# A change to a kernel

A Trainium2 kernel in Tile for eight cores. Each change is traced through the code before it is run; then its result is given, and at the end why.

## The inputs

From the reference program:

~~~python
kernel_name = 'mk_adj_preln_d1_adj_r2_415518'
_drawn_inputs = setup_float32
def setup_float32(seed: int=0):
    np.random.seed(seed)
    _w = jnp.asarray
    def _rec_inputs():
        import jax
        import jax.numpy as jnp
        _gk = jax.random.key(0)
        x = -0.0005207 + 1.001 * jax.random.normal(jax.random.fold_in(_gk, 1), (8192, 256), jnp.float32)
        _a = jax.random.bernoulli(jax.random.fold_in(_gk, 2), 0.000976562, (8192, 8192))
        _a = jnp.logical_or(_a, jnp.eye(8192, dtype=bool))
        _af = _a.astype(jnp.float32)
        _af = _af * jax.random.uniform(jax.random.fold_in(_gk, 3), (8192, 8192), jnp.float32, 0.05, 1)
        adj = _af
        return (x, adj)
    x, adj = _rec_inputs()
    def _L0_gnn_setup():
        import jax, jax.numpy as jnp
        import numpy as np
        N = 2048
        IN_F = 256
        OUT_F = 256
        key = jax.random.key(0)
        k1, k2, k3, k4 = jax.random.split(key, 4)
        x = jax.random.normal(k1, (N, IN_F), dtype=jnp.float32)
        adj = jax.random.uniform(k2, (N, N), dtype=jnp.float32)
        bound = 1.0 / np.sqrt(IN_F)
        W = jax.random.uniform(k3, (OUT_F, IN_F), minval=-bound, maxval=bound, dtype=jnp.float32)
        b = jax.random.uniform(k4, (OUT_F,), minval=-bound, maxval=bound, dtype=jnp.float32)
        return {'x': x, 'adj': adj, 'W': W, 'b': b}
    _L0_gnn_all = _L0_gnn_setup()
    _L0_gnn_in = {k: v for k, v in _L0_gnn_all.items() if k in ('W', 'b')}
    del _L0_gnn_all
    return {'x': x, 'adj': adj, 'L0_gnn_W': _L0_gnn_in['W'], 'L0_gnn_b': _L0_gnn_in['b']}
def setup_float32(seed=0):
    import zlib
    import numpy as np
    out = dict(_drawn_inputs(seed))
    spreads = {}
    factors = {}
    for name, (base, spread) in spreads.items():
        noise = np.random.default_rng([zlib.crc32(name.encode()), seed]).standard_normal(out[name].shape)
        drawn = base * np.exp(spread * noise) if base else spread * noise
        out[name] = jnp.asarray(drawn.astype(out[name].dtype))
    for name, factor in factors.items():
        out[name] = (out[name] * factor).astype(out[name].dtype)
    return out
def setup_inputs():
    return {k: jnp.asarray(v).astype(jnp.bfloat16) for k, v in setup_float32(0).items()}
~~~

## The kernel

This version passes the check below.

~~~python
import concourse.tile as tile
from concourse import mybir
from concourse.libnrt import (
    CoreAddress,
    get_dma_mask_from_physical,
    logical_to_physical_core_id,
)
from concourse.masks import make_identity
BF = mybir.dt.bfloat16
F32 = mybir.dt.float32
U32 = mybir.dt.uint32
ACT = mybir.ActivationFunctionType
ALU = mybir.AluOpType
ENG = mybir.EngineType
GROUP = [list(range(8))]
EPS = 1e-5
STEPS = 8
BUDGET = [0, 16, 32, 48, 56, 56, 56, 36]
def input_shard_spec():
    eight = ("core_a", "core_b", "hbm")
    return {"x": (eight, None), "adj": (eight, None)}
def route_to_rank0(arm):
    logical = arm.logical - arm.logical % 8
    phys = logical_to_physical_core_id(logical, arm.node_id_4)
    to = CoreAddress.from_physical(phys)
    return to.pnc, to.rid, get_dma_mask_from_physical(arm.pa.phys, phys)
def kernel(tc, ins, outs):
    nc = tc.nc
    x, adj, W, b = ins["x"], ins["adj"], ins["L0_gnn_W"], ins["L0_gnn_b"]
    out = outs[0]
    adj_v = adj.rearrange("(m bb x e) (c a w) -> bb e a x m c w", m=4, bb=4, x=32, e=2, c=8, a=4)
    x_v = x.rearrange("(m bb x e) f -> m x bb (e f)", m=4, bb=4, x=32, e=2)
    out_v = out.rearrange("(c m bb x e) f -> bb e m x c f", c=8, m=4, bb=4, x=32, e=2)
    with (
        tc.sbuf_pool(name="const", bufs=1) as cp,
        tc.sbuf_pool(name="work", bufs=2) as wp,
        tc.sbuf_pool(name="stage", bufs=2) as sp,
        tc.sbuf_pool(name="tpool", bufs=20) as tp,
        tc.psum_pool(name="acc", bufs=1) as pacc,
        tc.psum_pool(name="pmisc", bufs=1) as pm,
    ):
        ident = cp.tile([128, 128], BF, name="ident")
        identf = cp.tile([128, 128], F32, name="identf")
        ind = cp.tile([128, 4, 32], F32, name="ind")
        qmask = cp.tile([128, 4], F32, name="qmask")
        wsb = cp.tile([128, 2, 256], BF, name="wsb")
        wT = cp.tile([128, 2, 256], BF, name="wT")
        bsb = cp.tile([128, 256], BF, name="bsb")
        xt = cp.tile([128, STEPS, 256], BF, name="xt")
        xb = cp.tile([128, STEPS, 256], F32, name="xb")
        dcol = cp.tile([128, STEPS], F32, name="dcol")
        st = cp.tile([128, STEPS, 6], F32, name="st")
        mv = cp.tile([128, STEPS, 2], F32, name="mv")
        rstd = cp.tile([128, STEPS], F32, name="rstd")
        nmr = cp.tile([128, STEPS], F32, name="nmr")
        mhalf = cp.tile([128, STEPS], F32, name="mhalf")
        G = [cp.tile([128, 8, 256], BF, name=f"G{k}") for k in range(STEPS)]
        R = [cp.tile([128, 8, 256], BF, name=f"R{k}") for k in range(STEPS)]
        po = [pacc.tile([128, 2, 256], F32, name=f"po{i}") for i in range(4)]
        stage, T, todo, started = {}, {}, [], set()
        left = {i: 64 for i in range(STEPS)}
        hT, hw = {}, {}
        def load(k, ms=range(4)):
            if k not in stage:
                stage[k] = sp.tile([128, 4, 8, 256], BF, name="A")
            src = adj_v[k // 2, k % 2]
            for m in ms:
                for a in range(4):
                    nc.sync.dma_start(out=stage[k][32 * a : 32 * a + 32, m], in_=src[a][:, m])
        def norm_a(k):
            h = wp.tile([128, 256], BF, name="h")
            nc.scalar.activation(
                h[:], xt[:, k, :], ACT.Relu, bias=nmr[:, k : k + 1], scale=rstd[:, k : k + 1]
            )
            ph = pm.tile([128, 2, 128], BF, name="pt", bufs=2)
            for fh in range(2):
                nc.tensor.transpose(ph[:, fh, :], h[:, 128 * fh : 128 * fh + 128], ident[:])
            hT[k] = wp.tile([128, 2, 128], BF, name="hT")
            nc.vector.tensor_copy(hT[k][:], ph[:])
        def norm_b(k):
            hw[k] = pm.tile([128, 256], F32, name="pw")
            for fh in range(2):
                nc.tensor.matmul(
                    hw[k][:], lhsT=hT[k][:, fh, :], rhs=wT[:, fh, :], start=(fh == 0), stop=(fh == 1)
                )
        def pe_block(i, s, c):
            bb, e = s // 2, s % 2
            bank, half = i // 2, i % 2
            left[i] -= 1
            lhsT = T[i, bb][:].bitcast(BF).rearrange("p c m (x e) -> p c e (m x)", e=2)
            nc.tensor.matmul(
                po[bank][:, half, :],
                lhsT=lhsT[:, c, e, :],
                rhs=G[s][:, c, :],
                start=bank not in started,
                stop=left[i] == 0,
                skip_group_check=True,
            )
            started.add(bank)
        def run(n):
            for _ in range(min(n, len(todo))):
                pe_block(*todo.pop(0))
        order = tc.manual_schedule(engines={ENG.PE, ENG.SP, ENG.DVE, ENG.Activation})
        with (
            tc.collective(
                replica_groups=GROUP, shared_outs=[t[:] for t in G + R], sems=2 * STEPS
            ) as cc,
            order,
        ):
            load(0, [0])
            for m in range(4):
                nc.sync.dma_start(
                    out=xt[32 * m : 32 * m + 32].rearrange("p (bb e) f -> p bb (e f)", e=2), in_=x_v[m]
                )
            nc.sync.dma_start(out=wsb[:], in_=W.rearrange("(h p) f -> p h f", p=128))
            load(0, [1, 2, 3])
            nc.sync.dma_start(out=bsb[:], in_=b[:].partition_broadcast(128))
            nc.gpsimd.memset(mhalf[:], -0.5)
            make_identity(nc, ident[:])
            make_identity(nc, identf[:])
            nc.vector.reduce_sum(
                ind[:, 0, :], identf[:].rearrange("p (a y) -> p y a", a=4), axis=mybir.AxisListType.X
            )
            for a in range(1, 4):
                nc.vector.tensor_copy(ind[:, a, :], ind[:, 0, :])
            nc.vector.reduce_sum(
                qmask[:], identf[:].rearrange("p (a y) -> p a y", a=4), axis=mybir.AxisListType.X
            )
            for k in range(STEPS):
                nc.vector.bn_stats(st[:, k, :], xt[:, k, :])
                nc.vector.bn_aggr(mv[:, k, :], st[:, k, :])
                if k in (0, STEPS - 1):
                    s = slice(0, 1) if k == 0 else slice(1, STEPS)
                    n = s.stop - s.start
                    nc.vector.tensor_scalar(rstd[:, s], mv[:, s, 1], EPS, None, op0=ALU.add)
                    nc.gpsimd.tensor_tensor(
                        out=rstd[:, s], in0=rstd[:, s], in1=mhalf[:, :n], op=ALU.pow
                    )
            for s in (slice(0, 1), slice(1, STEPS)):
                nc.vector.scalar_tensor_tensor(
                    out=nmr[:, s], in0=mv[:, s, 0], scalar=-1.0, in1=rstd[:, s],
                    op0=ALU.mult, op1=ALU.mult,
                )
            for fh in range(2):
                pw = pm.tile([128, 2, 128], BF, name="pt", bufs=2)
                for oh in range(2):
                    nc.tensor.transpose(pw[:, oh, :], wsb[:, oh, 128 * fh : 128 * fh + 128], ident[:])
                nc.scalar.copy(wT[:, fh, :], pw[:].rearrange("p a c -> p (a c)"))
            for k in range(STEPS):
                A = stage.pop(k)
                flat = A[:].rearrange("p m c w -> p m (c w)")
                if k + 1 < STEPS:
                    load(k + 1)
                rs = wp.tile([128, 4], F32, name="rs")
                if k == 0:
                    nc.scalar.activation(
                        flat[:, 0], flat[:, 0], ACT.Copy, accum_out=rs[:, 0:1]
                    )
                norm_a(k)
                for m in range(1 if k == 0 else 0, 3):
                    nc.scalar.activation(
                        flat[:, m], flat[:, m], ACT.Copy, accum_out=rs[:, m : m + 1]
                    )
                norm_b(k)
                nc.gpsimd.tensor_tensor(out=xb[:, k, :], in0=xt[:, k, :], in1=bsb[:], op=ALU.add)
                nc.vector.tensor_scalar(
                    flat[:, 3], flat[:, 3], 1.0, 0.0, op0=ALU.mult, op1=ALU.add,
                    accum_out=rs[:, 3:4],
                )
                pd = pm.tile([128, 4], F32, name="pd")
                nc.tensor.matmul(
                    pd[:], lhsT=ind[:].rearrange("p a y -> p (a y)"), rhs=rs[:], start=True, stop=True
                )
                Au = A[:].rearrange("p m c w -> p (m c w)").bitcast(U32).rearrange(
                    "p (m c bb x) -> p m c bb x", m=4, c=8, bb=4
                )
                def flip(bb):
                    t = tp.tile([128, 8, 4, 32], U32, name="T")
                    T[k, bb] = t
                    nc.vector.transpose(
                        out=t[:].rearrange("p c m x -> p m c x"), in_=Au[:, :, :, bb, :]
                    )
                flip(0)
                deg = wp.tile([128, 1], F32, name="deg")
                dj = wp.tile([128, 4], F32, name="dj")
                nc.vector.scalar_tensor_tensor(
                    out=dj[:], in0=pd[:], scalar=1.0, in1=qmask[:], op0=ALU.add, op1=ALU.mult,
                    accum_out=deg[:],
                )
                d = dcol[:, k : k + 1]
                nc.gpsimd.tensor_tensor(out=d, in0=deg[:], in1=mhalf[:, 0:1], op=ALU.pow)
                flip(1)
                g = wp.tile([128, 256], BF, name="g", bufs=3)
                nc.vector.tensor_scalar(g[:], hw[k][:], d, None, op0=ALU.mult)
                cc.remote_dma_broadcast_einops(
                    G[k][:], g[:], remote_sem=cc.sems[k], repeat="R p f -> S p R f"
                )
                cc.wait_inc(cc.sems[k], 16, acquire=[G[k][:]])
                flip(2)
                flip(3)
                nc.vector.scalar_tensor_tensor(
                    out=xb[:, k, :], in0=g[:], scalar=d, in1=xb[:, k, :], op0=ALU.mult, op1=ALU.add
                )
                if k > 0:
                    todo += [(i, k - 1, c) for i in range(k) for c in range(8)]
                    todo += [(k, s, c) for s in range(k) for c in range(8)]
                    todo.sort()
                run(BUDGET[k])
            todo += [(i, STEPS - 1, c) for i in range(STEPS) for c in range(8)]
            todo.sort()
            for i in range(STEPS):
                while todo and todo[0][0] == i:
                    pe_block(*todo.pop(0))
                nc.vector.scalar_tensor_tensor(
                    out=R[i][:, 0, :], in0=po[i // 2][:, i % 2, :], scalar=dcol[:, i : i + 1],
                    in1=xb[:, i, :], op0=ALU.mult, op1=ALU.add,
                )
            for arm in tc.SwitchCoreId([ENG.Pool, ENG.SP]):
                rank = arm.logical % 8
                pid, rid, mask = route_to_rank0(arm)
                for i in range(STEPS):
                    sem = cc.sems[STEPS + i]
                    if rank:
                        cc.remote_dma(
                            R[i][:, rank, :], R[i][:, 0, :], remote_sem=sem,
                            pid=pid, routing_id=rid, dma_engine_mask=mask,
                        )
                        continue
                    cc.wait_inc(sem, 3 * 16 + 4 * 8, acquire=[R[i][:, 1:, :]])
                    for m in range(4):
                        nc.sync.dma_start(
                            out=out_v[i // 2, i % 2, m], in_=R[i][32 * m : 32 * m + 32]
                        )
~~~

## The check

Each version is built for the chip and then run in the instruction-level simulator with its race detector on. The run must end, and the outputs must be finite and agree with the reference within bounds. A version can fail by a data race, a semaphore race, a deadlock, NaN or inf, wrong values, a read of memory that it has not written, or a refusal by the build. The simulator fills memory that was never written with NaN and refuses most reads of bytes that still belong to an earlier tile. Tile gives a tile its slot at its first write; tiles of one tag take their slots in the order in which the code first writes them, while other ready work may be reordered; a deadlock over slots is found when the kernel is built.

## Change 1, to the kernel above

~~~diff
--- before.py
+++ after.py
@@ -15,7 +15,7 @@
 GROUP = [list(range(8))]
 EPS = 1e-5
 STEPS = 8
-BUDGET = [0, 16, 32, 48, 56, 56, 56, 36]
+BUDGET = [0, 8, 24, 40, 44, 52, 52, 52, 32]
 def input_shard_spec():
     eight = ("core_a", "core_b", "hbm")
     return {"x": (eight, None), "adj": (eight, None)}
@@ -34,15 +34,15 @@
     with (
         tc.sbuf_pool(name="const", bufs=1) as cp,
         tc.sbuf_pool(name="work", bufs=2) as wp,
-        tc.sbuf_pool(name="stage", bufs=2) as sp,
+        tc.sbuf_pool(name="stage", bufs=5) as sp,
         tc.sbuf_pool(name="tpool", bufs=20) as tp,
         tc.psum_pool(name="acc", bufs=1) as pacc,
         tc.psum_pool(name="pmisc", bufs=1) as pm,
     ):
         ident = cp.tile([128, 128], BF, name="ident")
         identf = cp.tile([128, 128], F32, name="identf")
-        ind = cp.tile([128, 4, 32], F32, name="ind")
-        qmask = cp.tile([128, 4], F32, name="qmask")
+        ind = cp.tile([128, 32], F32, name="ind")
+        ones = cp.tile([1, 128], F32, name="ones")
         wsb = cp.tile([128, 2, 256], BF, name="wsb")
         wT = cp.tile([128, 2, 256], BF, name="wT")
         bsb = cp.tile([128, 256], BF, name="bsb")
@@ -57,28 +57,43 @@
         G = [cp.tile([128, 8, 256], BF, name=f"G{k}") for k in range(STEPS)]
         R = [cp.tile([128, 8, 256], BF, name=f"R{k}") for k in range(STEPS)]
         po = [pacc.tile([128, 2, 256], F32, name=f"po{i}") for i in range(4)]
+        junk = R[STEPS - 1][:].rearrange("p r f -> p (r f)")
         stage, T, todo, started = {}, {}, [], set()
         left = {i: 64 for i in range(STEPS)}
-        hT, hw = {}, {}
-        def load(k, ms=range(4)):
-            if k not in stage:
-                stage[k] = sp.tile([128, 4, 8, 256], BF, name="A")
+        h, hT, hw, rs, g = {}, {}, {}, {}, {}
+        def load(k, halves=(0, 1)):
             src = adj_v[k // 2, k % 2]
-            for m in ms:
-                for a in range(4):
-                    nc.sync.dma_start(out=stage[k][32 * a : 32 * a + 32, m], in_=src[a][:, m])
-        def norm_a(k):
-            h = wp.tile([128, 256], BF, name="h")
+            for mh in halves:
+                stage[k, mh] = sp.tile([128, 2, 8, 256], BF, name="A")
+                for m in range(2):
+                    for a in range(4):
+                        nc.sync.dma_start(
+                            out=stage[k, mh][32 * a : 32 * a + 32, m], in_=src[a][:, 2 * mh + m]
+                        )
+        def stats(k):
+            nc.vector.bn_stats(st[:, k, :], xt[:, k, :])
+            nc.vector.bn_aggr(mv[:, k, :], st[:, k, :])
+        def inv_std(lo, hi):
+            s = slice(lo, hi)
+            nc.vector.tensor_scalar(rstd[:, s], mv[:, s, 1], EPS, None, op0=ALU.add)
+            nc.gpsimd.tensor_tensor(out=rstd[:, s], in0=rstd[:, s], in1=mhalf[:, s], op=ALU.pow)
+            nc.vector.scalar_tensor_tensor(
+                out=nmr[:, s], in0=mv[:, s, 0], scalar=-1.0, in1=rstd[:, s],
+                op0=ALU.mult, op1=ALU.mult,
+            )
+        def norm_h(k):
+            h[k] = wp.tile([128, 256], BF, name="h")
             nc.scalar.activation(
-                h[:], xt[:, k, :], ACT.Relu, bias=nmr[:, k : k + 1], scale=rstd[:, k : k + 1]
-            )
-            ph = pm.tile([128, 2, 128], BF, name="pt", bufs=2)
+                h[k][:], xt[:, k, :], ACT.Relu, bias=nmr[:, k : k + 1], scale=rstd[:, k : k + 1]
+            )
+        def norm_t(k, eng):
+            ph = pm.tile([128, 2, 128], BF, name="pt")
             for fh in range(2):
-                nc.tensor.transpose(ph[:, fh, :], h[:, 128 * fh : 128 * fh + 128], ident[:])
+                nc.tensor.transpose(ph[:, fh, :], h[k][:, 128 * fh : 128 * fh + 128], ident[:])
             hT[k] = wp.tile([128, 2, 128], BF, name="hT")
-            nc.vector.tensor_copy(hT[k][:], ph[:])
-        def norm_b(k):
-            hw[k] = pm.tile([128, 256], F32, name="pw")
+            eng.tensor_copy(hT[k][:], ph[:])
+        def norm_w(k):
+            hw[k] = pm.tile([128, 256], F32, name="pw", bufs=2)
             for fh in range(2):
                 nc.tensor.matmul(
                     hw[k][:], lhsT=hT[k][:, fh, :], rhs=wT[:, fh, :], start=(fh == 0), stop=(fh == 1)
@@ -100,112 +115,120 @@
         def run(n):
             for _ in range(min(n, len(todo))):
                 pe_block(*todo.pop(0))
-        order = tc.manual_schedule(engines={ENG.PE, ENG.SP, ENG.DVE, ENG.Activation})
+        def act_sum(k, m):
+            src = stage[k, m // 2][:, m % 2].rearrange("p c w -> p (c w)")
+            nc.scalar.activation(junk, src, ACT.Copy, accum_out=rs[k][:, m : m + 1])
+        def dve_sum(k, m):
+            src = stage[k, m // 2][:, m % 2].rearrange("p c w -> p (c w)")
+            nc.vector.tensor_scalar(
+                src, src, 1.0, 0.0, op0=ALU.mult, op1=ALU.add, accum_out=rs[k][:, m : m + 1]
+            )
+        def flip(k, mh, bb):
+            if mh == 0:
+                T[k, bb] = tp.tile([128, 8, 4, 32], U32, name="T")
+            src = stage[k, mh][:].rearrange("p m c w -> p (m c w)").bitcast(U32).rearrange(
+                "p (m c bb x) -> p m c bb x", m=2, c=8, bb=4
+            )
+            nc.vector.transpose(
+                out=T[k, bb][:].rearrange("p c m x -> p m c x")[:, 2 * mh : 2 * mh + 2],
+                in_=src[:, :, :, bb, :],
+            )
+        order = tc.manual_schedule(
+            engines={ENG.PE, ENG.SP, ENG.DVE, ENG.Activation, ENG.Pool}
+        )
         with (
             tc.collective(
                 replica_groups=GROUP, shared_outs=[t[:] for t in G + R], sems=2 * STEPS
             ) as cc,
             order,
         ):
-            load(0, [0])
             for m in range(4):
                 nc.sync.dma_start(
                     out=xt[32 * m : 32 * m + 32].rearrange("p (bb e) f -> p bb (e f)", e=2), in_=x_v[m]
                 )
             nc.sync.dma_start(out=wsb[:], in_=W.rearrange("(h p) f -> p h f", p=128))
-            load(0, [1, 2, 3])
+            load(0)
             nc.sync.dma_start(out=bsb[:], in_=b[:].partition_broadcast(128))
             nc.gpsimd.memset(mhalf[:], -0.5)
+            nc.gpsimd.memset(ones[:], 1.0)
+            warm = wp.tile([128, 1], F32, name="warm", bufs=1)
+            nc.scalar.activation(warm[:], mhalf[:, 0:1], ACT.Relu)
             make_identity(nc, ident[:])
-            make_identity(nc, identf[:])
+            nc.vector.tensor_copy(identf[:], ident[:])
             nc.vector.reduce_sum(
-                ind[:, 0, :], identf[:].rearrange("p (a y) -> p y a", a=4), axis=mybir.AxisListType.X
-            )
-            for a in range(1, 4):
-                nc.vector.tensor_copy(ind[:, a, :], ind[:, 0, :])
-            nc.vector.reduce_sum(
-                qmask[:], identf[:].rearrange("p (a y) -> p a y", a=4), axis=mybir.AxisListType.X
-            )
-            for k in range(STEPS):
-                nc.vector.bn_stats(st[:, k, :], xt[:, k, :])
-                nc.vector.bn_aggr(mv[:, k, :], st[:, k, :])
-                if k in (0, STEPS - 1):
-                    s = slice(0, 1) if k == 0 else slice(1, STEPS)
-                    n = s.stop - s.start
-                    nc.vector.tensor_scalar(rstd[:, s], mv[:, s, 1], EPS, None, op0=ALU.add)
-                    nc.gpsimd.tensor_tensor(
-                        out=rstd[:, s], in0=rstd[:, s], in1=mhalf[:, :n], op=ALU.pow
-                    )
-            for s in (slice(0, 1), slice(1, STEPS)):
-                nc.vector.scalar_tensor_tensor(
-                    out=nmr[:, s], in0=mv[:, s, 0], scalar=-1.0, in1=rstd[:, s],
-                    op0=ALU.mult, op1=ALU.mult,
-                )
+                ind[:], identf[:].rearrange("p (a y) -> p y a", a=4), axis=mybir.AxisListType.X
+            )
+            stats(0)
+            inv_std(0, 1)
+            for k in range(1, STEPS):
+                stats(k)
+            inv_std(1, STEPS)
+            norm_h(0)
             for fh in range(2):
-                pw = pm.tile([128, 2, 128], BF, name="pt", bufs=2)
+                pw = pm.tile([128, 2, 128], BF, name="pt")
                 for oh in range(2):
                     nc.tensor.transpose(pw[:, oh, :], wsb[:, oh, 128 * fh : 128 * fh + 128], ident[:])
                 nc.scalar.copy(wT[:, fh, :], pw[:].rearrange("p a c -> p (a c)"))
+            norm_t(0, nc.gpsimd)
+            norm_w(0)
             for k in range(STEPS):
-                A = stage.pop(k)
-                flat = A[:].rearrange("p m c w -> p m (c w)")
                 if k + 1 < STEPS:
                     load(k + 1)
-                rs = wp.tile([128, 4], F32, name="rs")
+                rs[k] = wp.tile([128, 4], F32, name="rs")
+                act_sum(k, 0)
+                for bb in range(4):
+                    flip(k, 0, bb)
+                act_sum(k, 1)
+                act_sum(k, 2)
+                if k > 0:
+                    nc.vector.scalar_tensor_tensor(
+                        out=xb[:, k - 1, :], in0=g[k - 1][:], scalar=dcol[:, k - 1 : k],
+                        in1=xb[:, k - 1, :], op0=ALU.mult, op1=ALU.add,
+                    )
+                dve_sum(k, 3)
+                n = BUDGET[k]
                 if k == 0:
-                    nc.scalar.activation(
-                        flat[:, 0], flat[:, 0], ACT.Copy, accum_out=rs[:, 0:1]
+                    norm_h(1)
+                run(n // 2)
+                if k + 1 < STEPS:
+                    norm_t(k + 1, nc.gpsimd)
+                run(n // 4)
+                if k + 1 < STEPS:
+                    norm_w(k + 1)
+                run(n - n // 2 - n // 4)
+                pd = pm.tile([128, 1], F32, name="pd")
+                nc.tensor.matmul(
+                    pd[:], lhsT=ones[:], rhs=ones[:, 0:1], start=True, stop=False, skip_group_check=True
+                )
+                for m in range(4):
+                    nc.tensor.matmul(
+                        pd[32 * m : 32 * m + 32], lhsT=ind[:], rhs=rs[k][:, m : m + 1],
+                        start=False, stop=True, skip_group_check=True, tile_position=(0, 32 * m),
                     )
-                norm_a(k)
-                for m in range(1 if k == 0 else 0, 3):
-                    nc.scalar.activation(
-                        flat[:, m], flat[:, m], ACT.Copy, accum_out=rs[:, m : m + 1]
-                    )
-                norm_b(k)
+                for bb in range(4):
+                    flip(k, 1, bb)
+                d = dcol[:, k : k + 1]
+                nc.gpsimd.tensor_tensor(out=d, in0=pd[:], in1=mhalf[:, 0:1], op=ALU.pow)
+                g[k] = wp.tile([128, 256], BF, name="g", bufs=3)
+                nc.scalar.activation(g[k][:], hw[k][:], ACT.Copy, scale=d)
+                cc.remote_dma_broadcast_einops(
+                    G[k][:], g[k][:], remote_sem=cc.sems[k], repeat="R p f -> S p R f"
+                )
+                cc.wait_inc(cc.sems[k], 16, acquire=[G[k][:]])
                 nc.gpsimd.tensor_tensor(out=xb[:, k, :], in0=xt[:, k, :], in1=bsb[:], op=ALU.add)
-                nc.vector.tensor_scalar(
-                    flat[:, 3], flat[:, 3], 1.0, 0.0, op0=ALU.mult, op1=ALU.add,
-                    accum_out=rs[:, 3:4],
-                )
-                pd = pm.tile([128, 4], F32, name="pd")
-                nc.tensor.matmul(
-                    pd[:], lhsT=ind[:].rearrange("p a y -> p (a y)"), rhs=rs[:], start=True, stop=True
-                )
-                Au = A[:].rearrange("p m c w -> p (m c w)").bitcast(U32).rearrange(
-                    "p (m c bb x) -> p m c bb x", m=4, c=8, bb=4
-                )
-                def flip(bb):
-                    t = tp.tile([128, 8, 4, 32], U32, name="T")
-                    T[k, bb] = t
-                    nc.vector.transpose(
-                        out=t[:].rearrange("p c m x -> p m c x"), in_=Au[:, :, :, bb, :]
-                    )
-                flip(0)
-                deg = wp.tile([128, 1], F32, name="deg")
-                dj = wp.tile([128, 4], F32, name="dj")
-                nc.vector.scalar_tensor_tensor(
-                    out=dj[:], in0=pd[:], scalar=1.0, in1=qmask[:], op0=ALU.add, op1=ALU.mult,
-                    accum_out=deg[:],
-                )
-                d = dcol[:, k : k + 1]
-                nc.gpsimd.tensor_tensor(out=d, in0=deg[:], in1=mhalf[:, 0:1], op=ALU.pow)
-                flip(1)
-                g = wp.tile([128, 256], BF, name="g", bufs=3)
-                nc.vector.tensor_scalar(g[:], hw[k][:], d, None, op0=ALU.mult)
-                cc.remote_dma_broadcast_einops(
-                    G[k][:], g[:], remote_sem=cc.sems[k], repeat="R p f -> S p R f"
-                )
-                cc.wait_inc(cc.sems[k], 16, acquire=[G[k][:]])
-                flip(2)
-                flip(3)
-                nc.vector.scalar_tensor_tensor(
-                    out=xb[:, k, :], in0=g[:], scalar=d, in1=xb[:, k, :], op0=ALU.mult, op1=ALU.add
-                )
-                if k > 0:
-                    todo += [(i, k - 1, c) for i in range(k) for c in range(8)]
+                if k + 2 < STEPS:
+                    norm_h(k + 2)
+                if k + 1 < STEPS:
+                    todo += [(i, k, c) for i in range(k + 1) for c in range(8)]
                     todo += [(k, s, c) for s in range(k) for c in range(8)]
                     todo.sort()
-                run(BUDGET[k])
+            nc.vector.scalar_tensor_tensor(
+                out=xb[:, STEPS - 1, :], in0=g[STEPS - 1][:], scalar=dcol[:, STEPS - 1 : STEPS],
+                in1=xb[:, STEPS - 1, :], op0=ALU.mult, op1=ALU.add,
+            )
+            todo += [(STEPS - 1, s, c) for s in range(STEPS - 1) for c in range(8)]
+            todo.sort()
+            run(BUDGET[STEPS])
             todo += [(i, STEPS - 1, c) for i in range(STEPS) for c in range(8)]
             todo.sort()
             for i in range(STEPS):
~~~

### Trace

1. Hunks in order.
- BUDGET: nine entries instead of eight, counting PE blocks.
- Pools: tag "A" has 5 slots of half-size tiles `[128, 2, 8, 256]`. `ind` shrinks to `[128, 32]`, `qmask` goes, and `ones` `[1, 128]` arrives.
- `junk` aliases `R[7]`.
- `load`, `stats`, `inv_std`, `norm_h`, `norm_t(k, eng)` and `norm_w` replace the old helpers. Tag "pt" drops to one PSUM slot, and "pw" rises to two.
- `act_sum`, `dve_sum` and `flip(k, mh, bb)` are new. Pool joins the manual order.
- Preamble: `warm`, a cast of `ident` to `identf`, and early `norm_h(0)`, `norm_t(0)`, `norm_w(0)`.
- Main loop: reordered. `pd` is now `[128, 1]`, filled by five matmuls. `d` comes straight from `pd`, and `g[k]` is made on ScalarE.
- Tail: a last `xb` update and an extra run of 32 blocks.

2. SBUF space, in bytes per partition. tpool: 20 × 4096 = 81920. G and R: 16 × 4096 = 65536. stage: 5 × 8192 = 40960. Subtotal 188416. `xt` 4096 and `xb` 8192 give 200704. `wsb` 1024, `wT` 1024, `bsb` 512, `ident` 256, `identf` 512, `ind` 128, `ones` 512 give 204672. `dcol`, `st`, `mv`, `rstd`, `nmr`, `mhalf` add 384. Work: h 1024, hT 1024, g 1536, with rs and warm at about 96 after padding, so 3680. The total is 208736 against about 212992 usable (208 KiB). It fits by about 4 KiB on the printed allocations.

3. PSUM banks. `po` takes 4, "pt" 1, "pw" 2 and "pd" 1, which is 8. All eight banks are used, none over.

4. Could "A" starve? `load(0)` takes 2 slots, and `load(1)` at k=0 takes 2 more, so 4 of 5. At k=1, `load(2)` takes the fifth and then waits for the first half of step 0, whose readers are `act_sum(0, 0)`, `act_sum(0, 1)` and `flip(0, 0, bb)`, all earlier in their queues. At k=6 the same holds one step on. No cycle appears.

5. Could the 20 T slots starve under the new budgets? A tile `T[i, bb]` is free once blocks s=2bb and 2bb+1 are issued for i.
- k=1 runs 8, k=2 runs 24 and k=3 runs 40, each emptying `todo`.
- k=4 has 56 and runs 44: (0,3), (1,3), (2,3), (3,0), (3,1), then four of (3,2). Freed: T[0..3,0] and T[0..2,1], 7 tiles. Step 5 then holds 24 − 7 = 17.
- k=5 runs 52: (0..2,4), the rest of (3,2), (3,3), (3,4), (4,0). Freed in all: 8. Step 6 holds 28 − 8 = 20, exactly the limit.
- k=6 runs 52: (0..3,5), (4,1), (4,2), half of (4,3). Freed in all: 13. Step 7 holds 32 − 13 = 19.
Each needed release lies in an earlier iteration's PE work, so slot counting gives no deadlock.

6. Does `junk` race with incoming results on rank 0? A remote core sends `R[7]` only after blocks that read `G[7]`, which needs rank 0's `g[7]`. That needs `d`, `pd` and all of `rs[7]`, including the last `act_sum(7, 2)`. The chain `lhsT=ind[:], rhs=rs[k][:, m : m + 1]` orders the junk writes first.

7. Is `pd` accumulated soundly? The ones matmul writes 1.0 to all 128 rows with `start=True`, then four `start=False` matmuls write rows 32m to 32m+31. Bits set by the first make each later one add, as the Trainium skill's PSUM page describes for a matmul without `first_mm`. Operand sizes agree: K=128, M=32, N=1, and the column tile is 32m. Row p = 32m+y gets 1 plus the sum over the four a partitions of `rs` column m, the same degree that `qmask` used to select.

8. Which engine reads `pd`? The line is `nc.gpsimd.tensor_tensor(out=d, in0=pd[:], in1=mhalf[:, 0:1], op=ALU.pow)`, and `pd = pm.tile([128, 1], F32, name="pd")` comes from `pm`, a `tc.psum_pool`. The removed code read `pd` on VectorE, put `deg` in SBUF, and only then used Pool. The new operand is therefore PSUM on Pool. The Trainium skill's PSUM page says that GpSimd has no PSUM access in either direction, and that any GpSimd operation with a PSUM operand fails the back end's verifier. This is unconditional: it occurs for all eight k.

9. Is there another such access? `norm_t(0, nc.gpsimd)` and `norm_t(k + 1, nc.gpsimd)` run `eng.tensor_copy(hT[k][:], ph[:])`, with `ph = pm.tile([128, 2, 128], BF, name="pt")`. The destination `hT` is SBUF but the source is PSUM. The engine is named explicitly, so nothing routes the copy to VectorE or ScalarE. It is the earlier of the two in program order, and breaks the same rule. The other Pool work, such as `rstd`, `xb` and the memsets, touches SBUF alone.

10. Remaining places. `mhalf[:, s]` lies within its 8 columns and is written by the memset. `h` has two slots: `norm_h(2)` needs `h[0]` released by `norm_t(0)`, issued before the loop. `pw` with two slots holds `hw[k]` and `hw[k + 1]`, and `hw[k + 2]` waits for `g[k]`, issued one iteration earlier. `g` with three slots keeps `g[k - 1]` for the DVE update in iteration k. `T` halves mh=0 and mh=1 fill disjoint m ranges before any block of that k is queued. At k=7 the budget is 52, followed by the tail's 32; no index leaves the nine entries.

11. Weighing. Space, slots, accumulation and the `junk` alias all close. The Pool reads of `ph` and `pd` are illegal on every schedule, independent of data or timing, and are met while the kernel is built, before simulation could show a race or wrong value. No cycle was found that scheduling would report ahead of it. The forecast is a build refusal over a GpSimd instruction with a PSUM operand, first at the copy out of `ph` in `norm_t(0, nc.gpsimd)`.

Verdict before the run: the build refuses it (chance of passing: 3 in 100).

### Result

The version was refused by the build.

~~~text
ValueError: I-222 (InstTensorCopy): ins[0], tensor 'pt_218', is in PSUM, which the Pool engine (nc.gpsimd) cannot read or write, and the compiler refuses it. Issue this instruction on nc.vector or nc.scalar, or give it a tensor in SBUF
~~~

## Trying a fix

Step 9 found it: `pt_218` is `ph`, copied by I-222, an InstTensorCopy, in `norm_t(0, nc.gpsimd)`. The loop's `norm_t(k + 1, nc.gpsimd)` repeats it, and step 8's `pow` on `pd` is the same slip. VectorE must take both copies and put `pd` in SBUF before Pool's `pow`.

~~~diff
--- before.py
+++ after.py
@@ -170,5 +170,5 @@
                     nc.tensor.transpose(pw[:, oh, :], wsb[:, oh, 128 * fh : 128 * fh + 128], ident[:])
                 nc.scalar.copy(wT[:, fh, :], pw[:].rearrange("p a c -> p (a c)"))
-            norm_t(0, nc.gpsimd)
+            norm_t(0, nc.vector)
             norm_w(0)
             for k in range(STEPS):
@@ -192,5 +192,5 @@
                 run(n // 2)
                 if k + 1 < STEPS:
-                    norm_t(k + 1, nc.gpsimd)
+                    norm_t(k + 1, nc.vector)
                 run(n // 4)
                 if k + 1 < STEPS:
@@ -206,8 +206,10 @@
                         start=False, stop=True, skip_group_check=True, tile_position=(0, 32 * m),
                     )
+                deg = wp.tile([128, 1], F32, name="deg")
+                nc.vector.tensor_copy(deg[:], pd[:])
                 for bb in range(4):
                     flip(k, 1, bb)
                 d = dcol[:, k : k + 1]
-                nc.gpsimd.tensor_tensor(out=d, in0=pd[:], in1=mhalf[:, 0:1], op=ALU.pow)
+                nc.gpsimd.tensor_tensor(out=d, in0=deg[:], in1=mhalf[:, 0:1], op=ALU.pow)
                 g[k] = wp.tile([128, 256], BF, name="g", bufs=3)
                 nc.scalar.activation(g[k][:], hw[k][:], ACT.Copy, scale=d)
~~~

No Pool instruction then names a PSUM tile. Two `deg` slots add 64 padded bytes, leaving about 4 KiB. The new VectorE copies wait only for earlier PE work, whose T tiles were flipped before it, and T holds at most 20 tiles. The column-tiled `pd` matmuls and the `junk` alias have not yet been run, so a second fault may still hide there; passing is likely. Chance of passing: 83 in 100.

The patched version passed the check.

The run confirms for the check that both PSUM reads are cured; the patched version was not run on a chip. It gives up Pool's `hT` copies and an overlap: `flip(k, 1, bb)` now waits behind the `deg` copy, and so for the `pd` matmuls. The `deg` copy could follow the flips, or sit on ScalarE. "VectorE must take both copies" is too strict: the message allows `nc.vector` or `nc.scalar`. "wait only for earlier PE work" is false: from k=2 the `deg` copy also needs a slot that Pool's `pow` releases.

## Why change 1 failed

The Pool engine may neither read nor write PSUM, on any data or schedule; the Trainium skill's page "PSUM — Partial Sum Buffer" gives the rule. Before the change `norm_a` copied with `nc.vector.tensor_copy(hT[k][:], ph[:])`, and VectorE turned `pd` into the SBUF tile `deg` before Pool's `pow`. No run shows a refusal of the `pow` on `pd`, because the build stopped at an earlier instruction.

On a chip. The build refuses this version, so no program exists and nothing reaches a chip.

The trace in hindsight. The forecast was right. Step 9 decided it: it placed the explicit `nc.gpsimd` copy out of `ph` before the read of `pd` in step 8. The recount agrees: 208736 bytes of SBUF, eight PSUM banks, and T tiles held at 17, 20 and 19 for steps 5, 6 and 7. The refusal itself settles nothing about slots, `junk` or the accumulation in `pd`. The patched version keeps the five stage slots, the 20 T slots, the `junk` alias, the five `pd` matmuls and every entry of `BUDGET`, so its pass closes those doubts for the check.

To carry over. When a change moves work onto `nc.gpsimd`, or passes the engine as an argument, trace every operand to its pool: a tile from a PSUM pool can be neither read nor written there, even by a plain copy.
